# A change to a kernel

A Trainium2 kernel in Tile. Each change is traced through the code before it is run; then its result is given, and at the end why.

## The inputs

From the reference program:

~~~python
kernel_name = 'mk_conv_attn_hybrid_d2_conv_nchw96_f8f633'
~~~

The reference program's inputs, by name, type and shape:

~~~text
x: float32 [8, 96, 64, 64]
L0_conv_ln1_g: float32 [96]
L0_conv_ln1_b: float32 [96]
L0_conv_skip_scale: float32 [96]
L0_conv_ln2_g: float32 [96]
L0_conv_ln2_b: float32 [96]
L0_conv_skip_scale2: float32 [96]
L0_conv_in_proj_w: float32 [384, 96]
L0_conv_conv2d_w: float32 [192, 1, 3, 3]
L0_conv_conv2d_b: float32 [192]
L0_conv_x_proj_w: float32 [4, 38, 192]
L0_conv_dt_projs_w: float32 [4, 192, 6]
L0_conv_dt_projs_b: float32 [4, 192]
L0_conv_A_logs: float32 [768, 16]
L0_conv_Ds: float32 [768]
L0_conv_out_norm_g: float32 [192]
L0_conv_out_norm_b: float32 [192]
L0_conv_out_proj_w: float32 [96, 192]
L0_conv_cab_w1: float32 [32, 96, 3, 3]
L0_conv_cab_b1: float32 [32]
L0_conv_cab_w2: float32 [96, 32, 3, 3]
L0_conv_cab_b2: float32 [96]
L0_conv_ca_w1: float32 [3, 96, 1, 1]
L0_conv_ca_b1: float32 [3]
L0_conv_ca_w2: float32 [96, 3, 1, 1]
L0_conv_ca_b2: float32 [96]
L1_attn_Wqkv: float32 [96, 288]
L1_attn_bqkv: float32 [288]
L1_attn_Wff: float32 [96, 96]
L1_attn_bff: float32 [96]
L1_ffn_W1: float32 [384, 96]
L1_ffn_b1: float32 [384]
L1_ffn_W2: float32 [96, 384]
L1_ffn_b2: float32 [96]
~~~

## The kernel

This version passes the check below. Parts that the changes do not touch are left out, as marked.

~~~python
from contextlib import ExitStack
import numpy as np
import concourse.bass as bass
import concourse.tile as tile
from concourse import mybir
from concourse.masks import make_identity
F32 = mybir.dt.float32
F16 = mybir.dt.float16
BF16 = mybir.dt.bfloat16
F8 = mybir.dt.float8e5
AF = mybir.ActivationFunctionType
ALU = mybir.AluOpType
AX = mybir.AxisListType
PSUM = bass.MemoryType.PSUM
DRAM = bass.MemoryType.DRAM
B, C, H, W = 8, 96, 64, 64
L = H * W
NP = B // 2
DI = 192
NS = 16
K = 4
R = 6
G = 32
CH = 1024
NCH = L // CH
EPS = 1e-5
PR = 76
HD = 16
HID = 384
LN1G, LN1B, SKIP, LN2G, LN2B, SKIP2, CABB2, CAB2, BFF, B2 = range(10)
def phase_a(tc, a, xi_d, zs_d, inp_d, xd_d):
    nc = tc.nc
    with ExitStack() as ctx:
        cp = ctx.enter_context(tc.tile_pool(name="a_const", bufs=1))
        xp = ctx.enter_context(tc.tile_pool(name="a_x", bufs=2))
        sp = ctx.enter_context(tc.tile_pool(name="a_small", bufs=2))
        op = ctx.enter_context(tc.tile_pool(name="a_out", bufs=2))
        bp = ctx.enter_context(tc.tile_pool(name="a_big", bufs=1))
        ps = ctx.enter_context(tc.tile_pool(name="a_ps", bufs=6, space=PSUM))
        pst = ctx.enter_context(tc.tile_pool(name="a_pst", bufs=1, space=PSUM))
        ident = cp.tile([128, 128], F32, name="ident")
        make_identity(nc, ident)
        mean128 = cp.tile([128, 128], F32, name="mean128")
        nc.vector.memset(mean128, 1.0 / 128)
        vec = cp.tile([C, 10], F32, name="vec")
        nc.sync.dma_start(vec, a["vec96"])
        eps = cp.tile([128, 1], F32, name="eps")
        nc.vector.memset(eps, EPS)
        convb = cp.tile([128, 2], F32, name="convb")
        nc.sync.dma_start(convb, a["convb"])
        xwa = cp.tile([128, 2, PR], F32, name="xwa")
        nc.sync.dma_start(xwa, a["xwa"])
        xwb = cp.tile([64, 2, PR], F32, name="xwb")
        nc.sync.dma_start(xwb, a["xwb"])
        win = cp.tile([C, 2 * DI], F32, name="win")
        nc.sync.dma_start(win, a["winT"])
        wmain = cp.tile([C, 9, 128], F32, name="wmain")
        wmix = cp.tile([C, 9, 128], F32, name="wmix")
        nc.vector.memset(wmix, 0.0)
        with tc.tile_pool(name="a_cw", bufs=2) as cw:
            for t in range(9):
                tap = cw.tile([C, DI], F32, name="tap")
# ... lines 63 to 69 left out
        for i in range(2):
            pad = cp.tile([C, H + 2, W + 2], F32, name=f"pad{i}")
            nc.gpsimd.memset(pad, 0.0)
            pads.append(pad)
        for b in range(B):
            p, half = divmod(b, 2)
            xt = xp.tile([128, G, C], F32, name="xt")
            nc.sync.dma_start(xt, a["x"][b].rearrange("(g p c) -> p g c", p=128, c=C))
            st = sp.tile([128, G, 6], F32, name="st")
            tmv = sp.tile([128, G, 2], F32, name="tmv")
# ... lines 80 to 84 left out
            gps = pst.tile([128, 2, G], F32, name="gps")
            nc.tensor.matmul(gps[:, 0, :], mean128, tm, start=True, stop=True)
            gm = sp.tile([128, G], F32, name="gm")
            nc.vector.tensor_copy(gm, gps[:, 0, :])
            q = sp.tile([128, G], F32, name="q")
# ... lines 90 to 93 left out
            r = sp.tile([128, G], F32, name="r")
            nc.scalar.activation(r, gps[:, 1, :], AF.Sqrt, bias=eps)
            nc.vector.reciprocal(r, r)
            s = sp.tile([128, G], F32, name="s")
# ... lines 98 to 101 left out
            nc.vector.tensor_mul(s, s, r)
            def wide(v):
                return v.unsqueeze(2).to_broadcast([128, G, C])
            xn = xp.tile([128, G, C], F32, name="xn")
# ... lines 106 to 110 left out
            for j in range(8):
                tp = ps.tile([128, 512], F32, name="ps")
# ... lines 113 to 123 left out
                ti = ps.tile([128, 512], F32, name="ps")
# ... lines 125 to 128 left out
                if j % 4 == 0:
                    inp = op.tile([C, 2048], F32, name="inp")
# ... lines 131 to 134 left out
            xis = bp.tile([128, L], F32, name="xis")
            mix = bp.tile([128, L], F32, name="mix")
            xiw = bp.tile([128, L], F32, name="xiw")
            mixw = bp.tile([64, L], F32, name="mixw")
            def flipped(t, at):
                return t.rearrange("p (w h) -> p h w", h=H)[:, at.start // W : at.stop // W, :]
            for j in range(8):
                if j % 4 == 0:
                    zss = op.tile([128, 2048], F32, name="zss")
                at = slice(j * 512, j * 512 + 512)
                for w, dst, bias in ((wmain, xis, 0), (wmix, mix, 1)):
                    pc = ps.tile([128, 512], F32, name="ps")
                    for t in range(9):
                        dy, dx = divmod(t, 3)
                        nc.tensor.matmul(
                            pc.rearrange("p (h w) -> p h w", w=W),
                            w[:, t, :],
# ... lines 152 to 154 left out
                        )
                    nc.scalar.activation(dst[:, at], pc, AF.Silu, bias=convb[:, bias : bias + 1])
                pz = ps.tile([128, 512], F32, name="ps")
                nc.tensor.matmul(
                    pz.rearrange("p (h w) -> p h w", w=W),
                    win[:, DI : DI + 128],
                    pad[:, 8 * j + 1 : 8 * j + 9, 1 : W + 1],
                    start=True,
                    stop=True,
                )
                nc.scalar.activation(zss[:, (j % 4) * 512 : (j % 4) * 512 + 512], pz, AF.Silu)
                if j % 4 == 3:
                    cols = slice((j - 3) * 512, (j + 1) * 512)
                    nc.gpsimd.tensor_copy(
                        flipped(xiw, cols), xis[:, cols].rearrange("p (h w) -> p h w", w=W)
                    )
                    nc.gpsimd.tensor_copy(
                        flipped(mixw, cols), mix[0:64, cols].rearrange("p (h w) -> p h w", w=W)
                    )
                    nc.sync.dma_start(xi_d[0][p][half][:, cols], xis[:, cols])
                    nc.sync.dma_start(xi_d[0][p][2][rows, cols], mix[0:64, cols])
                    nc.sync.dma_start(zs_d[p][half][:, cols], zss)
                    nc.sync.dma_start(zs_d[p][2][rows, cols], mix[64:128, cols])
            nc.sync.dma_start(xi_d[1][p][half], xiw)
            nc.sync.dma_start(xi_d[1][p][2][rows, :], mixw)
            for o, main, rest in ((0, xis, mix), (1, xiw, mixw)):
                for j in range(8):
                    if j % 2 == 0:
                        xd = op.tile([PR, 1024], F32, name="xd")
                    at = slice(j * 512, j * 512 + 512)
                    px = ps.tile([128, 512], F32, name="ps")
                    nc.tensor.matmul(px[0:PR, :], xwa[:, o, :], main[:, at], start=True, stop=False)
                    nc.tensor.matmul(
                        px[0:PR, :], xwb[:, o, :], rest[0:64, at], start=False, stop=True
                    )
                    nc.vector.tensor_copy(xd[:, (j % 2) * 512 : (j % 2) * 512 + 512], px[0:PR, :])
                    if j % 2 == 1:
                        nc.sync.dma_start(xd_d[o][b][:, (j - 1) * 512 : (j + 1) * 512], xd)
def phase_s(tc, a, xi_d, xd_d, dl_d, du_d):
    nc = tc.nc
    with ExitStack() as ctx:
        cp = ctx.enter_context(tc.tile_pool(name="s_const", bufs=1))
        wp = ctx.enter_context(tc.tile_pool(name="s_w", bufs=3))
        ps = ctx.enter_context(tc.tile_pool(name="s_ps", bufs=4, space=PSUM))
        dtw = cp.tile([2 * R, K, 3, 128], F32, name="dtw")
        nc.sync.dma_start(dtw, a["dtw"])
        dtb = cp.tile([128, K, 3], F32, name="dtb")
        nc.sync.dma_start(dtb, a["dtb"])
        for p in range(NP):
            for o in range(2):
                for c in range(NCH):
                    at = slice(c * CH, c * CH + CH)
                    xs = []
                    for T in range(3):
                        t = wp.tile([128, CH], F32, name=f"xs{T}")
                        nc.sync.dma_start(t, xi_d[o][p][T][:, at])
                        xs.append(t)
                    for i in range(2):
                        k = o + 2 * i
                        st = wp.tile([2 * R, CH], F32, name="st")
                        r0 = 64 + R * i
                        for b in range(2):
                            nc.sync.dma_start(
                                st[R * b : R * b + R, :], xd_d[o][2 * p + b][r0 : r0 + R, at]
                            )
                        for T in range(3):
                            pd = ps.tile([128, CH], F32, name="ps")
                            for h in range(CH // 512):
                                hs = slice(h * 512, h * 512 + 512)
                                nc.tensor.matmul(
                                    pd[:, hs], dtw[:, k, T, :], st[:, hs], start=True, stop=True
                                )
                            dl = wp.tile([128, CH], F32, name="dl")
                            nc.scalar.activation(
                                dl, pd, AF.Softplus, bias=dtb[:, k, T : T + 1]
                            )
                            nc.sync.dma_start(dl_d[k][p][T][:, at], dl)
                            du = wp.tile([128, CH], F32, name="du")
                            nc.vector.tensor_mul(du, dl, xs[T])
                            part = wp.tile([128, 3, CH], BF16, name="part")
                            nc.scalar.copy(part[:, 0, :], du)
                            nc.vector.tensor_sub(du, du, part[:, 0, :])
                            nc.scalar.copy(part[:, 1, :], du)
                            nc.gpsimd.tensor_sub(part[:, 2, :], du, part[:, 1, :])
                            for s in range(3):
                                nc.sync.dma_start(
                                    du_d[k][p][T][:, 32 * s : 32 * s + 32, at], part[:, s, :]
                                )
class InOrder:
    def __init__(self, tc):
        self.tc, self.last = tc, None
    def matmul(self, *args, **kw):
        traced = self.tc.nc.cur_bb.bb.instructions
        n = len(traced)
        self.tc.nc.tensor.matmul(*args, **kw)
        for i in traced[n:]:
            if i.engine == mybir.EngineType.PE:
                if self.last is not None:
                    self.tc.add_manual_dep(
                        i,
                        self.last.name,
                        mybir.DependencyInfo(
                            mybir.DependencyClass.NoSync, mybir.DependencyReason.DATA
                        ),
                        reason="order",
                    )
                self.last = i
def phase_b(tc, a, xi_d, xd_d, dl_d, du_d, y_d):
    nc = tc.nc
    with ExitStack() as ctx:
        cp = ctx.enter_context(tc.tile_pool(name="b_const", bufs=1))
        bcp = ctx.enter_context(tc.tile_pool(name="b_bc", bufs=4))
        sp = ctx.enter_context(tc.tile_pool(name="b_s", bufs=8))
        wp = ctx.enter_context(tc.tile_pool(name="b_w", bufs=3))
        hcp = ctx.enter_context(tc.tile_pool(name="b_hc", bufs=8))
        ps = ctx.enter_context(tc.tile_pool(name="b_ps", bufs=3, space=PSUM))
        psy = ctx.enter_context(tc.tile_pool(name="b_psy", bufs=1, space=PSUM))
        sel = cp.tile([96, 4, 128], BF16, name="sel")
        with tc.tile_pool(name="b_tmp", bufs=1) as tp:
            self32 = tp.tile([96, 4, 128], F32, name="self32")
            nc.sync.dma_start(self32, a["sel"])
            nc.vector.tensor_copy(sel, self32)
        add = cp.tile([128, 4, 32], F32, name="add")
        nc.sync.dma_start(add, a["add"])
        am = cp.tile([128, K * 3 * 16], F32, name="am")
        nc.sync.dma_start(am, a["alog"])
        nc.scalar.activation(am, am, AF.Exp)
        nc.vector.tensor_scalar_mul(am, am, -1.0)
        dsk = cp.tile([128, K, 3], F32, name="dsk")
        nc.sync.dma_start(dsk, a["ds"])
        dsum = cp.tile([128, 3], F32, name="dsum")
        nc.vector.tensor_add(dsum, dsk[:, 0, :], dsk[:, 1, :])
        nc.vector.tensor_add(dsum, dsum, dsk[:, 2, :])
        nc.vector.tensor_add(dsum, dsum, dsk[:, 3, :])
        ys = [cp.tile([128, L], F32, name=f"y{T}") for T in range(3)]
        pe = InOrder(tc)
        halves = [slice(h * 512, h * 512 + 512) for h in range(CH // 512)]
        jobs = [
            (p, k, ci, T) for p in range(NP) for k in (1, 3, 0, 2)
            for ci in range(NCH) for T in range(3)
        ]
        units = [(job, q, j) for job in range(len(jobs)) for q in range(4) for j in range(4)]
        chunk, carries, bcs, S, pbs, hcs, yps = {}, {}, {}, {}, {}, {}, {}
        def where(job):
            p, k, ci, T = jobs[job]
            c = NCH - 1 - ci if k >= 2 else ci
            return p, k, ci, c, T, slice(c * CH, c * CH + CH)
        def load(job):
            p, k, ci, c, T, at = where(job)
            if T == 0:
                if ci == 0:
                    carries[p, k] = wp.tile([128, 3, 16], F32, name="carry", bufs=2)
                for b in range(2):
                    t = bcp.tile([128, 2, CH], F32, name="bc")
                    for i in range(2):
                        r0 = 32 * (k // 2) + 16 * i
                        nc.sync.dma_start(
                            t[:, i, :],
                            xd_d[k % 2][2 * p + b][r0 : r0 + 16, at]
                            .unsqueeze(1)
                            .to_broadcast([16, 8, CH]),
                        )
                    bcs[job // 3, b] = t
            for j in range(4):
                S[job, j] = sp.tile([96, CH], BF16, name="S")
                nc.sync.dma_start(S[job, j], du_d[k][p][T][j, :, at])
        def spread(u):
            job, q, j = units[u]
            if q == 0 and j == 0:
                load(job)
            pbs[u] = ps.tile([128, CH], F32, name="pb")
            for hs in halves:
                pe.matmul(pbs[u][:, hs], sel[:, q, :], S[job, j][:, hs], start=True, stop=True)
        def scan(u):
            job, q, j = units[u]
            p, k, ci, c, T, at = where(job)
            g = 4 * j + q
            step, last = (-1, 0) if k >= 2 else (1, CH - 1)
            m = bcs[job // 3, j // 2 if T == 2 else T]
            carry = carries[p, k][:, T, g : g + 1]
            dl = wp.tile([128, CH], F32, name="dl", bufs=4)
            nc.sync.dma_start(
                dl,
                dl_d[k][p][T][8 * g : 8 * g + 8, at].unsqueeze(0).to_broadcast([16, 8, CH]),
            )
            ai = (k * 3 + T) * 16 + g
            da = wp.tile([128, CH], F32, name="da")
            nc.scalar.activation(da, dl, AF.Exp, scale=am[:, ai : ai + 1])
            pb = pbs.pop(u)
            nc.vector.tensor_mul(pb, pb, m[:, 0, :])
            hh = wp.tile([128, CH], F32, name="hh")
            nc.vector.tensor_tensor_scan(
                hh[:, ::step], da[:, ::step], pb[:, ::step],
                0.0 if ci == 0 else carry, ALU.mult, ALU.add,
            )
            if ci < NCH - 1:
                nc.scalar.copy(carry, hh[:, last : last + 1])
            hc = hcp.tile([128, CH], F32, name="hc")
            nc.gpsimd.tensor_mul(hc, hh, m[:, 1, :])
            hcs[u] = hc
        def total(u):
            job, q, j = units[u]
            if q == 0:
                yps[job] = psy.tile([128, CH], F32, name="yp")
            for hs in halves:
                for i in range(4):
                    pe.matmul(
                        yps[job][32 * i : 32 * i + 32, hs], add[:, q, :],
                        hcs[u - 3 + i][:, hs],
                        start=(q == 0), stop=(q == 3),
                    )
            for i in range(4):
                hcs.pop(u - 3 + i)
            if q == 3:
                merge(job)
        def merge(job):
            p, k, ci, c, T, at = where(job)
            y, yp = ys[T], yps.pop(job)
            if k % 2:
                m = CH // H
                yv = y.rearrange("p (h w) -> p w h", w=W)[:, c * m : c * m + m, :]
                pv = yp.rearrange("p (w h) -> p w h", h=H)
                if k == 1:
                    nc.vector.tensor_copy(yv, pv)
                else:
                    nc.vector.tensor_add(yv, pv, yv)
                return
            if k == 0:
                xs = wp.tile([128, CH], F32, name="xs", bufs=2)
                nc.sync.dma_start(xs, xi_d[0][p][T][:, at])
                nc.vector.scalar_tensor_tensor(
                    y[:, at], xs, dsum[:, T : T + 1], y[:, at], ALU.mult, ALU.add
                )
            nc.vector.tensor_add(y[:, at], yp, y[:, at])
            if k == 2:
                nc.sync.dma_start(y_d[p][T][:, at], y[:, at])
        ahead = 3
        for u in range(ahead):
            spread(u)
        for u in range(len(units)):
            scan(u)
            if u + ahead < len(units):
                spread(u + ahead)
            if u % 4 == 0 and u > 0:
                total(u - 1)
        total(len(units) - 1)
def phase_c(tc, a, y_d, zs_d, inp_d, x1_d):
    nc = tc.nc
    with ExitStack() as ctx:
        cp = ctx.enter_context(tc.tile_pool(name="c_const", bufs=1))
        lp = ctx.enter_context(tc.tile_pool(name="c_load", bufs=3))
        wp = ctx.enter_context(tc.tile_pool(name="c_work", bufs=3))
        ps = ctx.enter_context(tc.tile_pool(name="c_ps", bufs=4, space=PSUM))
        lo, hi, whole = slice(0, 64), slice(64, 128), slice(0, 128)
        def ones(name, *blocks):
            t = cp.tile([128, 128], F32, name=name)
            nc.vector.memset(t, 0.0)
            for rows, columns in blocks:
                nc.vector.memset(t[rows, columns], 1.0)
            return t
        full = ones("full", (whole, whole))
        adds = {
# ... lines 417 to 424 left out
        eps = cp.tile([128, 1], F32, name="eps")
        nc.vector.memset(eps, EPS)
        vec = cp.tile([C, 10], F32, name="vec")
        nc.sync.dma_start(vec, a["vec96"])
        on = cp.tile([128, 2, 3], F32, name="on")
        nc.sync.dma_start(on, a["on"])
        wo = cp.tile([128, 3, C], F32, name="wo")
        nc.sync.dma_start(wo, a["woT"])
        for p in range(NP):
            for j in range(NCH):
                sl = slice(j * CH, j * CH + CH)
                yt, zt = [], []
                for T in range(3):
                    t = lp.tile([128, CH], F32, name=f"yt{T}")
                    nc.sync.dma_start(t, y_d[p][T][:, sl])
                    yt.append(t)
                    t = lp.tile([128, CH], F32, name=f"zt{T}")
                    nc.sync.dma_start(t, zs_d[p][T][:, sl])
                    zt.append(t)
                def sums(v, T):
                    t = ps.tile([128, CH], F32, name="ps")
                    for h in range(CH // 512):
                        hs = slice(h * 512, h * 512 + 512)
                        src = [q for q in range(3) if (T, q) in adds]
                        for q in src:
                            nc.tensor.matmul(
                                t[:, hs],
                                adds[T, q],
                                v[q][:, hs],
                                start=(q == src[0]),
                                stop=(q == src[-1]),
                            )
                    return t
                for T, t in enumerate([sums(yt, T) for T in range(3)]):
                    nc.vector.scalar_tensor_tensor(
# ... lines 460 to 462 left out
                for T in range(3):
                    t = wp.tile([128, CH], F32, name=f"sq{T}", bufs=2)
                    nc.scalar.activation(t, yt[T], AF.Square)
                    sq.append(t)
                for T in range(3):
                    v = sums(sq, T)
                    rs = wp.tile([128, CH], F32, name="rs")
# ... lines 470 to 480 left out
                for b in range(2):
                    inp = lp.tile([C, CH], F32, name="inp")
                    nc.sync.dma_start(inp, inp_d[2 * p + b][:, sl])
                    po = ps.tile([128, CH], F32, name="ps")
# ... lines 485 to 496 left out
def phase_d(tc, a, x1_d, out):
    nc = tc.nc
    with ExitStack() as ctx:
        cp = ctx.enter_context(tc.tile_pool(name="d_const", bufs=1))
        bp = ctx.enter_context(tc.tile_pool(name="d_big", bufs=2))
        b1p = ctx.enter_context(tc.tile_pool(name="d_big1", bufs=1))
        wp = ctx.enter_context(tc.tile_pool(name="d_work", bufs=2))
        ps = ctx.enter_context(tc.tile_pool(name="d_ps", bufs=3, space=PSUM))
        ps1 = ctx.enter_context(tc.tile_pool(name="d_ps1", bufs=1, space=PSUM))
        def load(name, shape):
            t = cp.tile(shape, F32, name=f"c_{name}")
            nc.sync.dma_start(t, a[name])
            return t
        ones = cp.tile([C, C], F32, name="ones")
        nc.vector.memset(ones, 1.0)
        eps = cp.tile([C, 1], F32, name="eps")
# ... lines 513 to 522 left out
        w1q = cp.tile([C, HID], F8, name="w1q")
        w2q = cp.tile([128, 3, C], F8, name="w2q")
        b1q = cp.tile([128, 3], F8, name="b1q")
        b2q = cp.tile([C, 1], F8, name="b2q")
        b1f = cp.tile([128, 3], F32, name="b1f")
        b2f = cp.tile([C, 1], F32, name="b2f")
# ... lines 529 to 537 left out
        for i in range(2):
            t = cp.tile([C, H + 2, W + 2], F32, name=f"pad{i}")
            nc.gpsimd.memset(t, 0.0)
            pads.append(t)
            t = cp.tile([96, H + 2, W + 2], F32, name=f"gpad{i}")
            nc.gpsimd.memset(t, 0.0)
            gpads.append(t)
        def halves():
            return [slice(h * 512, h * 512 + 512) for h in range(CH // 512)]
        def normalized(v):
            t = ps.tile([128, CH], F32, name="ps")
            for hs in halves():
                nc.tensor.matmul(t[0:C, hs], ones, v[:, hs], start=True, stop=True)
            xc = wp.tile([C, CH], F32, name="xc")
            nc.vector.scalar_tensor_tensor(xc, t[0:C, :], -1.0 / C, v, ALU.mult, ALU.add)
            sq = wp.tile([C, CH], F32, name="sq")
            nc.scalar.activation(sq, xc, AF.Square)
            t = ps.tile([128, CH], F32, name="ps")
            for hs in halves():
                nc.tensor.matmul(t[0:C, hs], ones, sq[:, hs], start=True, stop=True)
            rs = wp.tile([C, CH], F32, name="rs")
# ... lines 559 to 561 left out
        for b in range(B):
            pad, gpad = pads[b % 2], gpads[b % 2]
            x1 = bp.tile([C, L], F32, name="x1")
# ... lines 565 to 576 left out
            def conv(w, src, taps, j):
                t = ps.tile([128, CH], F32, name="ps")
# ... lines 579 to 599 left out
            cb = b1p.tile([C, L], F32, name="cb")
            part = wp.tile([C, NCH], F32, name="part")
# ... lines 602 to 608 left out
            pooled = wp.tile([C, 1], F32, name="pooled")
            nc.vector.tensor_reduce(pooled, part, AX.X, ALU.add)
            pa = ps1.tile([128, 2], F32, name="pa")
            nc.tensor.matmul(pa[0:3, 0:1], ca1, pooled, start=True, stop=True)
            s1 = wp.tile([3, 1], F32, name="s1")
            nc.scalar.activation(s1, pa[0:3, 0:1], AF.Relu, bias=cab1, scale=1.0 / L)
            nc.tensor.matmul(pa[0:C, 1:2], ca2, s1, start=True, stop=True)
            s2 = wp.tile([C, 1], F32, name="s2")
            nc.scalar.activation(s2, pa[0:C, 1:2], AF.Sigmoid, bias=vec[:, CAB2 : CAB2 + 1])
            tn = b1p.tile([C + 1, L], F32, name="tn")
            nc.vector.memset(tn[C : C + 1, :], 1.0)
            vk = ps1.tile([128, C], F32, name="vk")
            for j in range(NCH):
                at = slice(j * CH, j * CH + CH)
                xin = wp.tile([C, CH], F32, name="xin")
# ... lines 624 to 631 left out
                for i in range(CH // 256):
                    pk = ps.tile([128, 2, 512], F32, name="ps")
                    kv = wp.tile([128, 2, 2 * C], F32, name="kv")
# ... lines 635 to 650 left out
            vkm = wp.tile([C, C], F32, name="vkm")
            nc.vector.tensor_mul(vkm, vk[0:C, :], hmask)
            pm = ps1.tile([128, C], F32, name="vk")
            nc.tensor.matmul(pm[0:C, :], vkm, wff, start=True, stop=True)
            mm = wp.tile([C, C], F32, name="mm")
            nc.vector.tensor_copy(mm, pm[0:C, :])
            for j in range(NCH):
                at = slice(j * CH, j * CH + CH)
                pq = ps.tile([128, CH], F32, name="ps")
                for h, hs in enumerate(halves()):
                    t0 = j * CH + h * 512
                    nc.tensor.matmul(
                        pq[0:C, hs], wqkv[:, 0:C], tn[:, t0 : t0 + 512], start=True, stop=True
                    )
                qt = wp.tile([C, CH], F32, name="qt")
                nc.scalar.copy(qt, pq[0:C, :])
                pt = ps.tile([128, CH], F32, name="ps")
                for hs in halves():
                    nc.tensor.matmul(pt[0:C, hs], mm, qt[:, hs], start=True, stop=True)
                t1 = x1[:, at]
                nc.vector.scalar_tensor_tensor(
                    t1, pt[0:C, :], vec[:, BFF : BFF + 1], t1, ALU.add, ALU.add
                )
                xc, rs = normalized(t1)
                x8 = wp.tile([C, CH], F8, name="x8")
                nc.vector.tensor_tensor(x8, xc, rs, ALU.mult, saturate=False)
                h8 = wp.tile([128, 3, CH], F8, name="h8")
                for i in range(3):
                    ph = ps.tile([128, CH], F32, name="ps")
                    for hs in halves():
                        nc.tensor.matmul(
                            ph[:, hs], w1q[:, i * 128 : i * 128 + 128], x8[:, hs],
                            start=True, stop=True,
                        )
                    h16 = wp.tile([128, CH], F16, name="h16")
                    nc.scalar.copy(h16, ph)
                    nc.vector.tensor_scalar(
                        h16, h16, b1f[:, i : i + 1], 0.0, ALU.add, ALU.max
                    )
                    nc.vector.tensor_copy(h8[:, i, :], h16, saturate=False)
                po = ps.tile([128, CH], F32, name="ps")
                for hs in halves():
                    for i in range(3):
                        nc.tensor.matmul(
                            po[0:C, hs], w2q[:, i, :], h8[:, i, hs],
                            start=(i == 0), stop=(i == 2),
                        )
                o16 = wp.tile([C, CH], F16, name="o16")
                nc.scalar.copy(o16, po[0:C, :])
                nc.vector.tensor_scalar(o16, o16, b2f, None, ALU.add)
                nc.gpsimd.tensor_add(t1, t1, o16)
            nc.sync.dma_start(out[b], x1)
def block(tc, a, out):
    with tc.tile_pool(name="dram", bufs=1, space=DRAM) as dp:
        def pairs(name):
            return [
                [dp.tile([128, L], F32, name=f"{name}{p}_{T}") for T in range(3)]
                for p in range(NP)
            ]
        zs_d, y_d = pairs("zs"), pairs("y")
        xi_d = [pairs(f"xi{o}") for o in range(2)]
        dl_d = [pairs(f"dl{k}") for k in range(K)]
        du_d = [
            [
                [dp.tile([4, 96, L], BF16, name=f"du{k}_{p}_{T}") for T in range(3)]
                for p in range(NP)
            ]
            for k in range(K)
        ]
        xd_d = [[dp.tile([PR, L], F32, name=f"xd{o}_{b}") for b in range(B)] for o in range(2)]
        inp_d = [dp.tile([C, L], F32, name=f"inp{b}") for b in range(B)]
        x1_d = [dp.tile([C, L], F32, name=f"x1_{b}") for b in range(B)]
        phase_a(tc, a, xi_d, zs_d, inp_d, xd_d)
        phase_s(tc, a, xi_d, xd_d, dl_d, du_d)
        phase_b(tc, a, xi_d, xd_d, dl_d, du_d, y_d)
        phase_c(tc, a, y_d, zs_d, inp_d, x1_d)
        phase_d(tc, a, x1_d, out)
def layouts(i):
    i = {n: np.asarray(v) for n, v in i.items()}
    l0 = {n[8:]: v for n, v in i.items() if n.startswith("L0_conv_")}
    f = np.float32
    def tiles(v):
        m = np.concatenate([v[..., 128:], v[..., 128:]], -1)
        return np.moveaxis(np.stack([v[..., :128], v[..., :128], m], -1), -2, 0)
    xpw = l0["x_proj_w"]
    xw = np.zeros((DI, 2, PR), f)
    dtw = np.zeros((2 * R, K, 3, 128), f)
    parts = (
        (0, slice(0, 128), 0, slice(0, 128)),
        (1, slice(0, 128), 1, slice(0, 128)),
        (2, slice(0, 64), 0, slice(128, 192)),
        (2, slice(64, 128), 1, slice(128, 192)),
    )
    for k in range(K):
        i0, o = divmod(k, 2)
        xw[:, o, 32 * i0 : 32 * i0 + 32] = xpw[k, R:].T
        xw[:, o, 64 + R * i0 : 64 + R * i0 + R] = xpw[k, :R].T
        for T, rows, b, ch in parts:
            dtw[R * b : R * b + R, k, T, rows] = l0["dt_projs_w"][k, ch, :].T
    sel = np.zeros((3, 4, 8, 4, NS, 8), f)
    add = np.zeros((NS, 8, 4, 4, 8), f)
    for q in range(4):
        for d in range(8):
            sel[:, q, d, q, :, d] = 1
            add[:, d, q, q, d] = 1
    alog = tiles(np.moveaxis(l0["A_logs"].reshape(K, DI, NS), 2, 1))
    alog = alog.reshape(16, 8, K, NS, 3).transpose(3, 1, 2, 4, 0)
# ... lines 758 to 771 left out
    out = {
# ... lines 773 to 778 left out
        "xwb": xw[128:],
        "dtw": dtw,
        "sel": sel.reshape(96, 4, 128),
        "add": add.reshape(128, 4, 32),
        "dtb": tiles(l0["dt_projs_b"]),
        "alog": alog.reshape(128, -1),
        "ds": tiles(l0["Ds"].reshape(K, DI)),
        "on": tiles(np.stack([l0["out_norm_g"], l0["out_norm_b"]])),
        "woT": woT,
        "cabw1": np.tile(l0["cab_w1"].transpose(1, 2, 3, 0).reshape(C, 9, 32), (1, 1, 3)),
        "cabw2": l0["cab_w2"].transpose(2, 1, 3, 0).reshape(96, 3, C),
        "cabb1": np.tile(l0["cab_b1"].reshape(32, 1), (3, 1)),
# ... lines 791 to 801 left out
def kernel(**inputs):
# ... lines 803 to 806 left out
    for name, v in layouts(inputs).items():
        arrays[f"in_{name}"] = v
        args[name] = nc.dram_tensor(
            f"in_{name}", v.shape, mybir.dt.from_np(v.dtype), kind="ExternalInput"
        ).ap()
    out = nc.dram_tensor("out", (B, C, L), F32, kind="ExternalOutput").ap()
# ... lines 813 to 817 left out
~~~

## The check

Each version is built for the chip and then run in the instruction-level simulator with its race detector on. The run must end, and the outputs must be finite and agree with the reference within bounds. A version can fail by a data race, a semaphore race, a deadlock, NaN or inf, wrong values, a read of memory that it has not written, or a refusal by the build. The simulator fills memory that was never written with NaN and refuses most reads of bytes that still belong to an earlier tile. Tile gives a tile its slot at its first write; tiles of one tag take their slots in the order in which the code first writes them, while other ready work may be reordered; a deadlock over slots is found when the kernel is built. The race detector takes semaphore waits and drains, with what follows from them, as order. Queue order serves between TensorE's matmuls and transposes, except in the row-tile case below; on another engine it does not order a compute instruction's write after an earlier compute instruction's read, whatever the distance. It also counts as data races, when nothing orders them, two engines on one PSUM bank and 32-partition quadrant, reads included; two matmuls from different row tiles of one tiling mode into one bank and quadrant; and two Pool instructions in which different Q7 cores both read or both write the same 16 partitions, the cores being counted from each operand's start partition. A wait on an engine's compute instruction covers its earlier compute instructions. Most reads of SBUF or PSUM bytes last written under another tensor's name are refused, padding included.

## Change 1, to the kernel above

~~~diff
--- before.py
+++ after.py
@@ -190,56 +190,6 @@
                     nc.vector.tensor_copy(xd[:, (j % 2) * 512 : (j % 2) * 512 + 512], px[0:PR, :])
                     if j % 2 == 1:
                         nc.sync.dma_start(xd_d[o][b][:, (j - 1) * 512 : (j + 1) * 512], xd)
-def phase_s(tc, a, xi_d, xd_d, dl_d, du_d):
-    nc = tc.nc
-    with ExitStack() as ctx:
-        cp = ctx.enter_context(tc.tile_pool(name="s_const", bufs=1))
-        wp = ctx.enter_context(tc.tile_pool(name="s_w", bufs=3))
-        ps = ctx.enter_context(tc.tile_pool(name="s_ps", bufs=4, space=PSUM))
-        dtw = cp.tile([2 * R, K, 3, 128], F32, name="dtw")
-        nc.sync.dma_start(dtw, a["dtw"])
-        dtb = cp.tile([128, K, 3], F32, name="dtb")
-        nc.sync.dma_start(dtb, a["dtb"])
-        for p in range(NP):
-            for o in range(2):
-                for c in range(NCH):
-                    at = slice(c * CH, c * CH + CH)
-                    xs = []
-                    for T in range(3):
-                        t = wp.tile([128, CH], F32, name=f"xs{T}")
-                        nc.sync.dma_start(t, xi_d[o][p][T][:, at])
-                        xs.append(t)
-                    for i in range(2):
-                        k = o + 2 * i
-                        st = wp.tile([2 * R, CH], F32, name="st")
-                        r0 = 64 + R * i
-                        for b in range(2):
-                            nc.sync.dma_start(
-                                st[R * b : R * b + R, :], xd_d[o][2 * p + b][r0 : r0 + R, at]
-                            )
-                        for T in range(3):
-                            pd = ps.tile([128, CH], F32, name="ps")
-                            for h in range(CH // 512):
-                                hs = slice(h * 512, h * 512 + 512)
-                                nc.tensor.matmul(
-                                    pd[:, hs], dtw[:, k, T, :], st[:, hs], start=True, stop=True
-                                )
-                            dl = wp.tile([128, CH], F32, name="dl")
-                            nc.scalar.activation(
-                                dl, pd, AF.Softplus, bias=dtb[:, k, T : T + 1]
-                            )
-                            nc.sync.dma_start(dl_d[k][p][T][:, at], dl)
-                            du = wp.tile([128, CH], F32, name="du")
-                            nc.vector.tensor_mul(du, dl, xs[T])
-                            part = wp.tile([128, 3, CH], BF16, name="part")
-                            nc.scalar.copy(part[:, 0, :], du)
-                            nc.vector.tensor_sub(du, du, part[:, 0, :])
-                            nc.scalar.copy(part[:, 1, :], du)
-                            nc.gpsimd.tensor_sub(part[:, 2, :], du, part[:, 1, :])
-                            for s in range(3):
-                                nc.sync.dma_start(
-                                    du_d[k][p][T][:, 32 * s : 32 * s + 32, at], part[:, s, :]
-                                )
 class InOrder:
     def __init__(self, tc):
         self.tc, self.last = tc, None
@@ -259,16 +209,19 @@
                         reason="order",
                     )
                 self.last = i
-def phase_b(tc, a, xi_d, xd_d, dl_d, du_d, y_d):
+def phase_b(tc, a, xi_d, xd_d, dl_d, du_d, ya_d, ys_d, y_d):
     nc = tc.nc
     with ExitStack() as ctx:
         cp = ctx.enter_context(tc.tile_pool(name="b_const", bufs=1))
         bcp = ctx.enter_context(tc.tile_pool(name="b_bc", bufs=4))
-        sp = ctx.enter_context(tc.tile_pool(name="b_s", bufs=8))
+        sp = ctx.enter_context(tc.tile_pool(name="b_s", bufs=4))
         wp = ctx.enter_context(tc.tile_pool(name="b_w", bufs=3))
         hcp = ctx.enter_context(tc.tile_pool(name="b_hc", bufs=8))
+        yp_ = ctx.enter_context(tc.tile_pool(name="b_y", bufs=3))
+        gp = ctx.enter_context(tc.tile_pool(name="b_bg", bufs=2))
         ps = ctx.enter_context(tc.tile_pool(name="b_ps", bufs=3, space=PSUM))
         psy = ctx.enter_context(tc.tile_pool(name="b_psy", bufs=1, space=PSUM))
+        psg = ctx.enter_context(tc.tile_pool(name="b_psg", bufs=1, space=PSUM))
         sel = cp.tile([96, 4, 128], BF16, name="sel")
         with tc.tile_pool(name="b_tmp", bufs=1) as tp:
             self32 = tp.tile([96, 4, 128], F32, name="self32")
@@ -286,22 +239,86 @@
         nc.vector.tensor_add(dsum, dsk[:, 0, :], dsk[:, 1, :])
         nc.vector.tensor_add(dsum, dsum, dsk[:, 2, :])
         nc.vector.tensor_add(dsum, dsum, dsk[:, 3, :])
-        ys = [cp.tile([128, L], F32, name=f"y{T}") for T in range(3)]
+        dtw = cp.tile([2 * R, K, 3, 128], F32, name="dtw")
+        nc.sync.dma_start(dtw, a["dtw"])
+        dtb = cp.tile([128, K, 3], F32, name="dtb")
+        nc.sync.dma_start(dtb, a["dtb"])
+        yps = psy.tile([128, 2, 256], F32, name="yp")
         pe = InOrder(tc)
         halves = [slice(h * 512, h * 512 + 512) for h in range(CH // 512)]
         jobs = [
             (p, k, ci, T) for p in range(NP) for k in (1, 3, 0, 2)
             for ci in range(NCH) for T in range(3)
         ]
-        units = [(job, q, j) for job in range(len(jobs)) for q in range(4) for j in range(4)]
-        chunk, carries, bcs, S, pbs, hcs, yps = {}, {}, {}, {}, {}, {}, {}
+        units = [(job, j, q) for job in range(len(jobs)) for j in range(4) for q in range(4)]
+        carries, bcs, S, dls, sts, pbs, hcs = {}, {}, {}, {}, {}, {}, {}
         def where(job):
             p, k, ci, T = jobs[job]
             c = NCH - 1 - ci if k >= 2 else ci
             return p, k, ci, c, T, slice(c * CH, c * CH + CH)
-        def load(job):
+        def steps(job):
             p, k, ci, c, T, at = where(job)
             if T == 0:
+                sts[job // 3] = gp.tile([2 * R, CH], F32, name="st", bufs=1)
+                r0 = 64 + R * (k // 2)
+                for b in range(2):
+                    nc.sync.dma_start(
+                        sts[job // 3][R * b : R * b + R, :],
+                        xd_d[k % 2][2 * p + b][r0 : r0 + R, at],
+                    )
+            xs = gp.tile([128, CH], F32, name="xs")
+            nc.sync.dma_start(xs, xi_d[k % 2][p][T][:, at])
+            yield
+            dl = gp.tile([128, CH], F32, name="dls")
+            for hs in halves:
+                pd = psg.tile([128, 512], F32, name="pg")
+                pe.matmul(
+                    pd, dtw[:, k, T, :], sts[job // 3][:, hs], start=True, stop=True
+                )
+                nc.scalar.activation(dl[:, hs], pd, AF.Softplus, bias=dtb[:, k, T : T + 1])
+                yield
+            du = gp.tile([128, CH], F32, name="du", bufs=1)
+            nc.gpsimd.tensor_mul(du, dl, xs)
+            nc.sync.dma_start(dl_d[k][p][T][:, at], dl)
+            yield
+            part = gp.tile([128, 3, CH], BF16, name="part", bufs=1)
+            nc.scalar.copy(part[:, 0, :], du)
+            yield
+            nc.gpsimd.tensor_sub(du, du, part[:, 0, :])
+            yield
+            nc.scalar.copy(part[:, 1, :], du)
+            yield
+            nc.gpsimd.tensor_sub(part[:, 2, :], du, part[:, 1, :])
+            yield
+            for s in range(3):
+                nc.sync.dma_start(du_d[k][p][T][:, 32 * s : 32 * s + 32, at], part[:, s, :])
+            yield
+        def join(p):
+            for T in range(3):
+                yc = gp.tile([128, L], F32, name="yc", bufs=1)
+                nc.sync.dma_start(yc, ys_d[1][p][T])
+                ycv = yc.rearrange("p (w h) -> p h w", h=H)
+                for c in range(NCH):
+                    at = slice(c * CH, c * CH + CH)
+                    rows = slice(c * CH // W, (c + 1) * CH // W)
+                    xs = gp.tile([128, CH], F32, name="jx")
+                    nc.sync.dma_start(xs, xi_d[0][p][T][:, at])
+                    yr = gp.tile([128, CH], F32, name="jy")
+                    nc.sync.dma_start(yr, ys_d[0][p][T][:, at])
+                    yield
+                    nc.scalar.mul(xs, xs, dsum[:, T : T + 1])
+                    yield
+                    nc.gpsimd.tensor_add(yr, yr, xs)
+                    yield
+                    yv = yr.rearrange("p (h w) -> p h w", w=W)
+                    nc.gpsimd.tensor_add(yv, yv, ycv[:, rows, :])
+                    yield
+                    nc.sync.dma_start(y_d[p][T][:, at], yr)
+                    yield
+        def fetch(u):
+            job, j, q = units[u]
+            p, k, ci, c, T, at = where(job)
+            if j == 0 and q == 0 and T == 0:
                 if ci == 0:
                     carries[p, k] = wp.tile([128, 3, 16], F32, name="carry", bufs=2)
                 for b in range(2):
@@ -315,33 +332,34 @@
                             .to_broadcast([16, 8, CH]),
                         )
                     bcs[job // 3, b] = t
-            for j in range(4):
+            if q == 0:
                 S[job, j] = sp.tile([96, CH], BF16, name="S")
                 nc.sync.dma_start(S[job, j], du_d[k][p][T][j, :, at])
+            g = 4 * j + q
+            dls[u] = wp.tile([128, CH], F32, name="dl", bufs=5)
+            nc.sync.dma_start(
+                dls[u],
+                dl_d[k][p][T][8 * g : 8 * g + 8, at].unsqueeze(0).to_broadcast([16, 8, CH]),
+            )
+        def weight(u):
+            job, j, q = units[u]
+            return bcs[job // 3, j // 2 if job % 3 == 2 else job % 3]
         def spread(u):
-            job, q, j = units[u]
-            if q == 0 and j == 0:
-                load(job)
+            job, j, q = units[u]
             pbs[u] = ps.tile([128, CH], F32, name="pb")
             for hs in halves:
                 pe.matmul(pbs[u][:, hs], sel[:, q, :], S[job, j][:, hs], start=True, stop=True)
         def scan(u):
-            job, q, j = units[u]
+            job, j, q = units[u]
             p, k, ci, c, T, at = where(job)
             g = 4 * j + q
             step, last = (-1, 0) if k >= 2 else (1, CH - 1)
-            m = bcs[job // 3, j // 2 if T == 2 else T]
             carry = carries[p, k][:, T, g : g + 1]
-            dl = wp.tile([128, CH], F32, name="dl", bufs=4)
-            nc.sync.dma_start(
-                dl,
-                dl_d[k][p][T][8 * g : 8 * g + 8, at].unsqueeze(0).to_broadcast([16, 8, CH]),
-            )
             ai = (k * 3 + T) * 16 + g
             da = wp.tile([128, CH], F32, name="da")
-            nc.scalar.activation(da, dl, AF.Exp, scale=am[:, ai : ai + 1])
+            nc.scalar.activation(da, dls.pop(u), AF.Exp, scale=am[:, ai : ai + 1])
             pb = pbs.pop(u)
-            nc.vector.tensor_mul(pb, pb, m[:, 0, :])
+            nc.vector.tensor_mul(pb, pb, weight(u)[:, 0, :])
             hh = wp.tile([128, CH], F32, name="hh")
             nc.vector.tensor_tensor_scan(
                 hh[:, ::step], da[:, ::step], pb[:, ::step],
@@ -350,54 +368,72 @@
             if ci < NCH - 1:
                 nc.scalar.copy(carry, hh[:, last : last + 1])
             hc = hcp.tile([128, CH], F32, name="hc")
-            nc.gpsimd.tensor_mul(hc, hh, m[:, 1, :])
+            nc.gpsimd.tensor_mul(hc, hh, weight(u)[:, 1, :])
             hcs[u] = hc
         def total(u):
-            job, q, j = units[u]
-            if q == 0:
-                yps[job] = psy.tile([128, CH], F32, name="yp")
-            for hs in halves:
+            job, j, q = units[u]
+            p, k, ci, c, T, at = where(job)
+            yp = yps[:, j % 2, :]
+            for n in range(4):
                 for i in range(4):
                     pe.matmul(
-                        yps[job][32 * i : 32 * i + 32, hs], add[:, q, :],
-                        hcs[u - 3 + i][:, hs],
-                        start=(q == 0), stop=(q == 3),
-                    )
+                        yp[32 * i : 32 * i + 32, :], add[:, n, :],
+                        hcs[u - 3 + n][:, 256 * i : 256 * i + 256],
+                        start=(n == 0), stop=(n == 3),
+                    )
+            for n in range(4):
+                hcs.pop(u - 3 + n)
+            y = yp_.tile([128, 256], F32, name="y")
+            o = k % 2
+            if k < 2:
+                nc.scalar.copy(y, yp)
+                nc.sync.dma_start(ya_d[o][p][T][c, j], y)
+                return
+            prev = yp_.tile([128, 256], F32, name="prev")
+            nc.sync.dma_start(prev, ya_d[o][p][T][c, j])
+            nc.vector.tensor_add(y, yp, prev)
             for i in range(4):
-                hcs.pop(u - 3 + i)
-            if q == 3:
-                merge(job)
-        def merge(job):
-            p, k, ci, c, T, at = where(job)
-            y, yp = ys[T], yps.pop(job)
-            if k % 2:
-                m = CH // H
-                yv = y.rearrange("p (h w) -> p w h", w=W)[:, c * m : c * m + m, :]
-                pv = yp.rearrange("p (w h) -> p w h", h=H)
-                if k == 1:
-                    nc.vector.tensor_copy(yv, pv)
-                else:
-                    nc.vector.tensor_add(yv, pv, yv)
-                return
-            if k == 0:
-                xs = wp.tile([128, CH], F32, name="xs", bufs=2)
-                nc.sync.dma_start(xs, xi_d[0][p][T][:, at])
-                nc.vector.scalar_tensor_tensor(
-                    y[:, at], xs, dsum[:, T : T + 1], y[:, at], ALU.mult, ALU.add
+                nc.sync.dma_start(
+                    ys_d[o][p][T][
+                        32 * j : 32 * j + 32, c * CH + 256 * i : c * CH + 256 * i + 256
+                    ],
+                    y[32 * i : 32 * i + 32, :],
                 )
-            nc.vector.tensor_add(y[:, at], yp, y[:, at])
-            if k == 2:
-                nc.sync.dma_start(y_d[p][T][:, at], y[:, at])
-        ahead = 3
+        def beside():
+            for job in range(2, len(jobs)):
+                yield job - 1, steps(job)
+                p, k, ci, T = jobs[job]
+                if p > 0 and k == 1 and ci == 1 and T == 0:
+                    yield len(jobs), join(p - 1)
+        todo = [g for g in beside()]
+        for job in range(2):
+            for _ in steps(job):
+                pass
+        ahead, early = 3, 4
+        for u in range(early):
+            fetch(u)
         for u in range(ahead):
             spread(u)
         for u in range(len(units)):
+            if u + early < len(units):
+                fetch(u + early)
             scan(u)
             if u + ahead < len(units):
                 spread(u + ahead)
             if u % 4 == 0 and u > 0:
                 total(u - 1)
+            elif u % 2 or u % 16 == 2:
+                for g in todo:
+                    if g[0] <= u // 16 + 1 or g[0] == len(jobs):
+                        try:
+                            next(g[1])
+                            break
+                        except StopIteration:
+                            todo.remove(g)
+                            break
         total(len(units) - 1)
+        for _ in join(NP - 1):
+            pass
 def phase_c(tc, a, y_d, zs_d, inp_d, x1_d):
     nc = tc.nc
     with ExitStack() as ctx:
@@ -708,6 +744,14 @@
                 for p in range(NP)
             ]
         zs_d, y_d = pairs("zs"), pairs("y")
+        ys_d = [pairs(f"ys{o}") for o in range(2)]
+        ya_d = [
+            [
+                [dp.tile([NCH, 4, 128, 256], F32, name=f"ya{o}_{p}_{T}") for T in range(3)]
+                for p in range(NP)
+            ]
+            for o in range(2)
+        ]
         xi_d = [pairs(f"xi{o}") for o in range(2)]
         dl_d = [pairs(f"dl{k}") for k in range(K)]
         du_d = [
@@ -721,8 +765,7 @@
         inp_d = [dp.tile([C, L], F32, name=f"inp{b}") for b in range(B)]
         x1_d = [dp.tile([C, L], F32, name=f"x1_{b}") for b in range(B)]
         phase_a(tc, a, xi_d, zs_d, inp_d, xd_d)
-        phase_s(tc, a, xi_d, xd_d, dl_d, du_d)
-        phase_b(tc, a, xi_d, xd_d, dl_d, du_d, y_d)
+        phase_b(tc, a, xi_d, xd_d, dl_d, du_d, ya_d, ys_d, y_d)
         phase_c(tc, a, y_d, zs_d, inp_d, x1_d)
         phase_d(tc, a, x1_d, out)
 def layouts(i):
~~~

### Trace

1. The diff, hunk by hunk.
- Hunk 1 removes `phase_s` with its pools `s_const`, `s_w` and `s_ps`. It wrote `dl_d` and `du_d`.
- Hunk 2 gives `phase_b` the arguments `ya_d` and `ys_d`, cuts `b_s` from 8 to 4 bufs, and adds the SBUF pools `b_y` and `b_bg` and the PSUM pool `b_psg`.
- Hunk 3 drops `ys`, loads `dtw` and `dtb`, makes one PSUM tile `yps` [128, 2, 256], reorders `units` to (job, j, q), and adds the generators `steps` and `join` and the head of `fetch`.
- Hunk 4 loads `S` at `q == 0`, moves the `dl` load into `fetch` with bufs=5, and adds `weight`.
- Hunk 5 rewrites `total`, removes `merge`, and adds `beside`, `todo` and the new main loop.
- Hunks 6 and 7 add the DRAM tiles `ys_d` and `ya_d` and drop the `phase_s` call.

2. Do the PSUM pools fit? The Trainium skill, page "PSUM — Partial Sum Buffer", gives each partition 8 banks of 2 KiB.
- `b_ps`: tag `pb` is [128, 1024] fp32, 4096 bytes, 2 banks; bufs=3 gives 6 banks.
- `b_psy`: `yp` was [128, 1024], 2 banks. It is now 2 × 256 × 4 = 2048 bytes, 1 bank.
- `b_psg`: `pg` is [128, 512] fp32, 1 bank.
- The sum is 6 + 1 + 1 = 8 banks, an exact fit.

3. Do the SBUF pools of `phase_b` fit? Bytes per partition, tag by tag:
- `b_const`: `sel` 4×128×2 = 1024, `add` 512, `am` 192×4 = 768, `dsk` 48, `dsum` 12, `dtw` 4×3×128×4 = 6144, `dtb` 48; 8556 before padding, about 8.5 KiB. `dtw` has 12 partitions but reserves its bytes on all 128.
- `b_bc`: `bc` [128, 2, 1024] fp32 is 8 KiB, × 4 = 32 KiB.
- `b_s`: `S` is 2 KiB, × 4 = 8 KiB.
- `b_w`: `carry` 192 × 2 = 384 bytes, `dl` 4 × 5 = 20 KiB, `da` 12 KiB, `hh` 12 KiB; about 44.4 KiB.
- `b_hc`: 4 × 8 = 32 KiB.
- `b_y`: `y` and `prev` are 1 KiB each, × 3 = 6 KiB.
- `b_bg`: `st` 4, `xs` 8, `dls` 8, `du` 4, `part` 6, `yc` 16, `jx` 8, `jy` 8; 62 KiB.
- The sum is 8.5 + 32 + 8 + 44.4 + 32 + 6 + 62 = 192.9 KiB, and `b_tmp` adds 2 KiB. The Trainium skill, page "SBUF — State Buffer", puts the usable space at about 208 KiB, which leaves some 13 KiB.

4. How many `next` calls does one `steps(job)` take? The yields: one after the loads, two in the `halves` loop, one after the `dl_d` store, four after the `part`/`du` operations, and one after the `du_d` stores, which is 9. The `dl_d` store is traced on call 4 and the `du_d` stores on call 9. A tenth call raises `StopIteration`, removes the entry and breaks, so it uses up a loop turn.

5. How many calls does the main loop offer? In each 16 values of `u`, the branch `elif u % 2 or u % 16 == 2` is taken at offsets 1, 2, 3, 5, 7, 9, 11, 13 and 15, which is 9 calls. At `u = 0` both branches are false. Each call serves only the first eligible entry of `todo`, and an exhausted entry stays at the front until removed. Supply is 9 per job and demand is 10.

6. When must `steps(job)` be traced? `fetch(u + early)` reaches unit 16·job at `u = 16·job − 4`, a turn with no generator call. It reads `du_d[k][p][T][0, :, at]` and `dl_d[k][p][T][0:8, at]`. The call number, counting from 1 at `u = 1`, is 9m + n for the n-th offset of window m.
- Jobs 0 and 1 are traced fully before the loop.
- `steps(2)` (key 1, eligible at once) takes calls 1 to 9, with its stores at `u = 15` and its removal at call 10, `u = 17`. The need is at `u = 28`, which is met.
- `steps(3)` takes calls 11 to 19; call 19 is `u = 33`, and the need is at 44.
- `steps(4)`: store on call 29, `u = 50`, need at 60.
- `steps(5)`: call 39, `u = 67`, need at 76.
- `steps(6)`: call 49, `u = 85`, need at 92.
- `steps(7)`: call 59, `u = 103`, need at 108.
- `steps(8)`: call 69, `u = 121`, need at 124.
- `steps(9)`: call 79 = 9·8 + 7, offset 11, `u = 139`, need at 140, met by one turn.
- `steps(10)`: calls 81 to 89; 89 = 9·9 + 8, offset 13, `u = 157`, need at 156, missed.
The eligibility test `g[0] <= u // 16 + 1` holds throughout, because the generators only fall behind. The first `join` entry follows job 51 in `todo`, so it changes none of these numbers.

7. What happens at `u = 156`? Job 10 is p = 0, k = 1, ci = 3, T = 1, `at` = 3072:4096. `fetch(160)` traces `nc.sync.dma_start(S[job, j], du_d[k][p][T][j, :, at])` with j = 0 before the three stores from `part`. Those columns of `du1_0_1` have no earlier writer: jobs 1, 4 and 7 wrote 0:3072, and `phase_s` is gone. Dependencies follow trace order, so the store at `u = 157` waits for this load instead of the reverse. The load reads unwritten DRAM on every schedule. The `dl_d` store of job 10 was call 84, well earlier, so `dls[160]` is sound. From job 11 on the lag grows over more `j` and then reaches `dl_d` too.

8. Where do those bytes go? Unwritten memory holds NaN. `S[10, 0]` feeds the `sel` matmul into `pb`, then `tensor_mul`, the scan, `hc`, `yp`, `ya_d`, `ys_d`, `y_d` and the output. The load is DRAM to SBUF, and the DMA's write makes `S` a written tile. The `du_d` bytes never carried another tensor's name in the printed lines. The printed rules state a NaN fill for such bytes, and a refusal for bytes of an earlier tile.

9. Do slot counts deadlock first? `S` has at most two live tiles, from fetch at u+4 and spread at u+3, against 4 bufs. `dl` has units u to u+4 live, 5 against 5. `hc` holds u−4 to u, 5 against 8. `pb`: `scan(u)` is traced before `spread(u + 3)`, so 3 suffice. `bc` holds two job triples, 4 against 4. `st` with bufs=1 is last read by the T = 2 matmuls before the next T = 0 generator starts. The stalled `join` entries allocate nothing until their first `next`. No cycle shows.

10. Is the new `total` sound? `yps` is one bank holding both halves. Each quadrant i gets `start` at n = 0 and accumulates through n = 3, and `InOrder` keeps the groups from interleaving. A start clears bits, not the other half's data. Tile serializes two engines on one bank within a tensor, which covers the copy from `yp` against the next matmuls. `add[:, n, :]` maps state rows to channel 8n + d, matching g = 4j + n. `ya_d[o]` is written at k < 2 before k ≥ 2 reads it, in the order (1, 3, 0, 2).

11. Are the new operands legal? The GpSimd operands `du`, `dl`, `xs`, `part`, `yr` and `ycv` are all in SBUF and start at partition 0. `nc.scalar.mul` with a pointer `dsum[:, T : T + 1]` is new, but the `join(NP - 1)` use maps onto an activation scale, which takes a per-partition operand. `tensor_add(y, yp, prev)` has one PSUM input.

12. The space sums, slots and operands close. The certain fault is the load of `du_d[1][0][1][0, :, 3072:4096]` at `u = 156`, traced before its writer. Later faults, such as unfinished `steps` entries when the loop ends, come after it. The fault can surface as a refused unwritten read or as NaN. Since the bytes are fresh DRAM filled with NaN and moved by DMA, NaN in `S` and onward is the likelier first report. The version is forecast to fail.

Verdict before the run: it produces NaN or inf (chance of passing: 2 in 100).

### Result

The version produced NaN or inf.

~~~text
NonfiniteError: du1_0_1_214 has 98304 nan elements, 100%
~~~

## Trying a fix

Step 7 found it: the message's du1_0_1 is k = 1, p = 0, T = 1, and 98304 = 96 × 1024, one whole `S` load. Repair needs more turns, free removal of exhausted entries, and joins behind `steps`, yet closed until `ys_d` is written and finished by the loop's end.

~~~diff
--- before.py
+++ after.py
@@ -403,7 +403,6 @@
             for job in range(2, len(jobs)):
                 yield job - 1, steps(job)
-                p, k, ci, T = jobs[job]
-                if p > 0 and k == 1 and ci == 1 and T == 0:
-                    yield len(jobs), join(p - 1)
+            for p in range(1, NP):
+                yield jobs.index((p, 1, 1, 0)), join(p - 1)
         todo = [g for g in beside()]
         for job in range(2):
@@ -423,7 +422,7 @@
             if u % 4 == 0 and u > 0:
                 total(u - 1)
-            elif u % 2 or u % 16 == 2:
-                for g in todo:
-                    if g[0] <= u // 16 + 1 or g[0] == len(jobs):
+            else:
+                for g in list(todo):
+                    if g[0] <= u // 16 + 1:
                         try:
                             next(g[1])
@@ -431,5 +430,4 @@
                         except StopIteration:
                             todo.remove(g)
-                            break
         total(len(units) - 1)
         for _ in join(NP - 1):
~~~

Each job now gets at least 12 turns for 9 steps, so its stores are traced by u = 16·job − 21, before the fetch at 16·job − 4. Three spare turns per job finish each 60-step join in about 20 jobs, starting two jobs after its `ys_d` is complete. Tile sizes are unchanged. The remaining risk is a fault in `total` or `join` that the early NaN hid, or a new slot cycle from the denser interleaving; neither shows in the code. Chance of passing: 82 in 100.

The patched version passed the check.

The run confirms that the patch cures the fault in the simulator; on a chip it was not run. It writes no wait by hand: with the stores traced first, Tile makes each load wait for them. It keeps `steps` and `join` beside the scan. With free removal nine turns per job would cover the nine yields of `steps`. The joins need the extra turns: 190 × 9 + 3 × 60 = 1890 turns are wanted inside the loop, against 9 × 192 = 1728. No run tested the hunks alone.

## Why change 1 failed

The deciding rule comes from the code's trace order: a load traced before its store has no earlier writer to wait for. In the passing kernel `phase_s` was traced whole before `phase_b`, which protected every `S` load. A chip would be harmed too: the load would take stale HBM bytes into `S` (not run).

The trace in hindsight. Steps 4 to 7 decided it; the call numbers recount correctly. Step 7's "From job 11 on the lag grows over more `j`" is false: job 11 stores at u = 175, before its j = 1 load at 176; job 12 (store 193, load 192) first loses j = 1. Step 10's "keeps the groups from interleaving" is false of the four groups of one `total`: with `n` outside `i` they alternate. This is harmless, because each has its own quadrant. Step 12 expected "NaN in `S` and onward"; the message names the source in DRAM, which settles NaN against a refused read. Step 11's case for `nc.scalar.mul` with `dsum` was a guess; the patched version keeps that line, the pool sizes and `total`, and passes, which settles steps 2, 3, 10 and 11 in the simulator. The unfinished `steps` entries of step 12 are absent there.

To carry over. When a producer phase becomes generators advanced inside the consumer's loop, count the `next` calls each needs, and the exhausting call where it uses up a turn, against the turns the loop offers. Then follow the lag job by job until a store is traced after the load that reads it.
